# Softmax-denominator reshuffle moved on chip, w1 bf16 scratch kept in its natural layout, and earlier or re-queued loads for LN1, LN2 and the projection

A Trainium2 kernel in raw Bass for eight cores, reviewed for correctness before it was run.

## The reference

~~~python
import numpy as np
import jax
import jax.numpy as jnp
def _softmax(x, axis=-1):
    return jax.nn.softmax(x, axis=axis)
def _gelu(x):
    return jax.nn.gelu(x, approximate=True)
def _silu(x):
    return jax.nn.silu(x)
def _sigmoid(x):
    return jax.nn.sigmoid(x)
def _layernorm(x, axis=-1, eps=1e-5):
    m = jnp.mean(x, axis=axis, keepdims=True)
    v = jnp.var(x, axis=axis, keepdims=True)
    return (x - m) / jnp.sqrt(v + eps)
def _scatter_add(tgt, idx, src, axis=0):
    return tgt.at[idx].add(src)
def _segment_sum(src, seg, n):
    return jax.ops.segment_sum(src, seg, n)
kernel_name = 'mk_seq_preln_d1_jaxref_1024_a85a97'
def setup_inputs(seed: int = 0):
    np.random.seed(seed)
    _w = jnp.asarray
    def _L0_attn_setup():
        import jax, jax.numpy as jnp
        import numpy as np
        DIM = 1024
        NUM_HEADS = 16
        HEAD_DIM = DIM // NUM_HEADS
        SCALE = HEAD_DIM ** (-0.5)
        key = jax.random.key(seed)
        k1, k2, k3 = jax.random.split(key, 3)
        x = jax.random.normal(k1, (4, 2048, DIM), dtype=jnp.float32)
        w_qkv = jax.random.normal(k2, (DIM, 3 * DIM), dtype=jnp.float32) * DIM ** (-0.5)
        b_qkv = jnp.zeros((3 * DIM,), dtype=jnp.float32)
        w_proj = jax.random.normal(k3, (DIM, DIM), dtype=jnp.float32) * DIM ** (-0.5)
        b_proj = jnp.zeros((DIM,), dtype=jnp.float32)
        return {'x': x, 'w_qkv': w_qkv, 'b_qkv': b_qkv, 'w_proj': w_proj, 'b_proj': b_proj}
    _L0_attn_in = _L0_attn_setup()
    def _L0_ffn_setup():
        import jax, jax.numpy as jnp
        import numpy as np
        MANT_BITS = 8
        _PWL_X = jnp.linspace(-4.0, 4.0, 33, dtype=jnp.float32)
        _PWL_Y = 0.5 * _PWL_X * (1.0 + jax.lax.erf(_PWL_X / jnp.sqrt(jnp.float32(2.0))))
        def float2fix(x, mantissa_bits):
            s = jnp.float32(2.0 ** mantissa_bits)
            q = jnp.round(x * s) / s
            return x + jax.lax.stop_gradient(q - x)
        def pwlin_gelu_basic(x, mantissa_bits_in, mantissa_bits_out):
            xq = float2fix(x, mantissa_bits_in)
            y = jnp.interp(xq, _PWL_X, _PWL_Y)
            y = jnp.where(xq > 4.0, xq, jnp.where(xq < -4.0, jnp.float32(0.0), y))
            return float2fix(y, mantissa_bits_out)
        key = jax.random.key(seed)
        k_x, k_w1, k_b1, k_w2, k_b2 = jax.random.split(key, 5)
        dim, ff_dim = (1024, 4096)
        B, S = (32, 512)
        sc1 = 1.0 / np.sqrt(dim)
        sc2 = 1.0 / np.sqrt(ff_dim)
        return {'x': jax.random.normal(k_x, (B, S, dim), dtype=jnp.float32), 'w1': jax.random.uniform(k_w1, (dim, ff_dim), jnp.float32, -sc1, sc1), 'b1': jax.random.uniform(k_b1, (ff_dim,), jnp.float32, -sc1, sc1), 'w2': jax.random.uniform(k_w2, (ff_dim, dim), jnp.float32, -sc2, sc2), 'b2': jax.random.uniform(k_b2, (dim,), jnp.float32, -sc2, sc2)}
    _L0_ffn_in = _L0_ffn_setup()
    _d = {
        "L0_attn_x": _L0_attn_in["x"],
        "L0_attn_w_qkv": _L0_attn_in["w_qkv"],
        "L0_attn_b_qkv": _L0_attn_in["b_qkv"],
        "L0_attn_w_proj": _L0_attn_in["w_proj"],
        "L0_attn_b_proj": _L0_attn_in["b_proj"],
        "L0_ffn_w1": _L0_ffn_in["w1"],
        "L0_ffn_b1": _L0_ffn_in["b1"],
        "L0_ffn_w2": _L0_ffn_in["w2"],
        "L0_ffn_b2": _L0_ffn_in["b2"],
    }
    _x0 = _d["L0_attn_x"]
    _d["L0_attn_x"] = jax.random.normal(jax.random.fold_in(jax.random.key(seed), 1), (16, 2048, 1024), dtype=_x0.dtype)
    del _x0
    return _d
def reference(L0_attn_x, L0_attn_w_qkv, L0_attn_b_qkv, L0_attn_w_proj, L0_attn_b_proj, L0_ffn_w1, L0_ffn_b1, L0_ffn_w2, L0_ffn_b2):
    def _L0_attn_ref(x, w_qkv, b_qkv, w_proj, b_proj):
        import jax, jax.numpy as jnp
        import numpy as np
        DIM = 1024
        NUM_HEADS = 16
        HEAD_DIM = DIM // NUM_HEADS
        SCALE = HEAD_DIM ** (-0.5)
        b, n, c = x.shape
        qkv = x @ w_qkv + b_qkv
        qkv = qkv.reshape(b, n, 3, NUM_HEADS, HEAD_DIM)
        qkv = jnp.transpose(qkv, (2, 0, 3, 1, 4))
        q, k, v = (qkv[0], qkv[1], qkv[2])
        attn = jnp.einsum('bhqd,bhkd->bhqk', q, k) * SCALE
        attn = jax.nn.softmax(attn, axis=-1)
        out = jnp.einsum('bhqk,bhkd->bhqd', attn, v)
        out = jnp.transpose(out, (0, 2, 1, 3)).reshape(b, n, c)
        return out @ w_proj + b_proj
    def _L0_ffn_ref(x, w1, b1, w2, b2):
        import jax, jax.numpy as jnp
        import numpy as np
        MANT_BITS = 8
        _PWL_X = jnp.linspace(-4.0, 4.0, 33, dtype=jnp.float32)
        _PWL_Y = 0.5 * _PWL_X * (1.0 + jax.lax.erf(_PWL_X / jnp.sqrt(jnp.float32(2.0))))
        def float2fix(x, mantissa_bits):
            s = jnp.float32(2.0 ** mantissa_bits)
            q = jnp.round(x * s) / s
            return x + jax.lax.stop_gradient(q - x)
        def pwlin_gelu_basic(x, mantissa_bits_in, mantissa_bits_out):
            xq = float2fix(x, mantissa_bits_in)
            y = jnp.interp(xq, _PWL_X, _PWL_Y)
            y = jnp.where(xq > 4.0, xq, jnp.where(xq < -4.0, jnp.float32(0.0), y))
            return float2fix(y, mantissa_bits_out)
        h = jnp.einsum('bsd,df->bsf', x, w1) + b1
        h = float2fix(h, MANT_BITS)
        h = pwlin_gelu_basic(h, MANT_BITS, MANT_BITS)
        h = float2fix(h, MANT_BITS)
        out = jnp.einsum('bsf,fd->bsd', h, w2) + b2
        return float2fix(out, MANT_BITS)
    x = L0_attn_x
    x = x + _L0_attn_ref(_layernorm(x, axis=-1), L0_attn_w_qkv, L0_attn_b_qkv, L0_attn_w_proj, L0_attn_b_proj)
    x = x + _L0_ffn_ref(_layernorm(x, axis=-1), L0_ffn_w1, L0_ffn_b1, L0_ffn_w2, L0_ffn_b2)
    return x
~~~

## The kernel before

This version passed the check below.

Parts that the change does not touch are left out, as marked.

~~~python
import contextlib
import numpy as np
import concourse.bass as bass
import concourse.mybir as mybir
from concourse.bass_utils import run_bass_kernel_spmd
F32 = mybir.dt.float32
BF16 = mybir.dt.bfloat16
I32 = mybir.dt.int32
I16 = mybir.dt.int16
AF = mybir.ActivationFunctionType
ALU = mybir.AluOpType
AX = mybir.AxisListType
NSEQ = 2
S = 2048
D = 1024
FF = 4096
NDC = 8
NTT = 16
NPAIR = 8
NG = NSEQ * NPAIR
QB = 512
NQB = S // QB
NKT = S // 128
TB = 512
NB = NSEQ * S // TB
NHM = FF // 128
NHP = NHM // 2
SCALE = 64.0 ** -0.5
EPS = 1e-5
RSQ_MAGIC = 1597463007.0
GUARD = 60.0
class Sem:
    def __init__(self, es, nc, name):
        self.sem = es.enter_context(nc.semaphore(name))
        self.n = 0
    def bump(self, by):
        self.n += by
        return (self, self.n)
class Queue:
# ... lines 40 to 53 left out
    def do(self, toks, fn, inc=True):
# ... lines 55 to 57 left out
        return tok
    def dma(self, toks, sem, fn):
        ws = self.waits(toks)
        self.items.append((ws, fn, sem.sem, 16))
        return sem.bump(16)
    def wait(self, toks):
        self.items.append((self.waits(toks), None, None, 0))
    def run(self, e):
        for ws, fn, sem, by in self.items:
            for s, v in ws:
                e.wait_ge(s, v)
            if fn is not None:
                ins = fn(e)
                if sem is not None:
                    ins.then_inc(sem, by)
class Ring:
    def __init__(self, slots):
        self.free = [(k, ()) for k in slots]
    def take(self):
        return self.free.pop(0)
    def give(self, k, *toks):
        self.free.append((k, toks))
class Lane:
    def __init__(self, points, tasks):
        self.points = points
        self.tasks = list(tasks)
        self.done = 0
    def step(self, t):
        t += 1
        if t >= self.points[-1][0]:
            self.pump(1 << 30)
            return
        for (a, n), (b, m) in zip(self.points, self.points[1:]):
            if a < t <= b:
                self.pump(n + -(-(m - n) * (t - a) // (b - a)) - self.done)
    def pump(self, n):
        while n > 0 and self.tasks:
# ... lines 95 to 98 left out
            except StopIteration:
                self.tasks.pop(0)
def all_of(gen):
    for _ in gen:
        pass
def build():
    nc = bass.Bass("TRN2", target_bir_lowering=False, dynamic_dma_scratch_size=16384)
    def dram(name, shape, dt, kind):
        return nc.dram_tensor(name, shape, dt, kind=kind).ap()
    x = dram("x", [NSEQ, S, D], F32, "ExternalInput")
    wqkv = dram("wqkv", [D, 3 * D], F32, "ExternalInput")
    bqkv = dram("bqkv", [3 * D], F32, "ExternalInput")
    wproj = dram("wproj", [D, D], F32, "ExternalInput")
    bproj = dram("bproj", [D], F32, "ExternalInput")
    w1 = dram("w1", [D, FF], F32, "ExternalInput")
    b1 = dram("b1", [FF], F32, "ExternalInput")
    w2 = dram("w2", [FF, D], F32, "ExternalInput")
    b2 = dram("b2", [D], F32, "ExternalInput")
    ident = dram("ident", [128, 128], F32, "ExternalInput")
    out = dram("out", [NSEQ, S, D], F32, "ExternalOutput")
    x1s = dram("x1s", [NSEQ, S, D], F32, "Internal")
    attd = dram("attd", [NSEQ, NTT, 128, NPAIR, 128], BF16, "Internal")
    xnd = dram("xnd", [4, 128, NDC, QB], BF16, "Internal")
    w2d = dram("w2d", [NHM, 128, D], BF16, "Internal")
    w1d = dram("w1d", [NHM, 128, NDC * 128], BF16, "Internal")
    dena = dram("dena", [2, 4, 512], F32, "Internal")
    denb = dram("denb", [2, 2, 512], F32, "Internal")
    es = contextlib.ExitStack()
    with es:
        def sb(name, shape, dt, st=None):
            return (st or es).enter_context(nc.sbuf_tensor(name, shape, dt))
        def sem(name):
            return Sem(es, nc, name)
        identb = sb("identb", [128, 128], BF16)
        ones32 = sb("ones32", [128, 32], BF16)
        onesq = sb("onesq", [128, 128], BF16)
        bqt = sb("bqt", [128, 16], F32)
        b1t = sb("b1t", [128, 32], F32)
        c025 = sb("c025", [128, 1], F32)
        gb = sb("gb", [128, NG], F32)
        gm = sb("gm", [128, 4], F32)
        gmb = sb("gmb", [128, 2], BF16)
        bst = sb("bst", [128, 4, 12], F32)
        st2 = sb("st2", [128, 32, 2], F32)
        lnr = sb("lnr", [128, 32, 2], F32)
        nt = sb("nt", [128, 4, 4], F32)
        xin = sb("xin", [128, 3, 1024], F32)
# ... lines 146 to 149 left out
        esX.close()
        xn2 = sb("xn2", [128, 2, NDC, TB], BF16)
        pS = es.enter_context(nc.psum_tensor("pS", [128, 2, 1024], F32))
        pO = es.enter_context(nc.psum_tensor("pO", [128, 2, 512], F32))
        pF = es.enter_context(nc.psum_tensor("pF", [128, 2, 512], F32))
        esA = contextlib.ExitStack()
        xn = sb("xn", [128, NDC, S], BF16, esA)
        wqk = sb("wqk", [128, 2, 2, NDC, 128], BF16, esA)
        wv = sb("wv", [128, NDC, 512], BF16, esA)
        vt0 = sb("vt0", [128, NTT, 512], BF16, esA)
        lnst = sb("lnst", [128, 32, 2], F32, esA)
        bvbc = sb("bvbc", [128, 1024], F32, esA)
        sq = sb("sq", [128, 4, 512], BF16, esA)
        stg = sb("stg", [128, 2, NDC, 128], BF16, esA)
        vt1 = sb("vt1", [128, NTT, 512], BF16, esA)
        qp = sb("qp", [128, 3, S], BF16, esA)
        kp = sb("kp", [128, 3, S], BF16, esA)
        PT = sb("PT", [128, 6, 1024], BF16, esA)
        att = sb("att", [128, 3, 512], BF16, esA)
        ue = sb("ue", [128, 3, 512], F32, esA)
        de = sb("de", [128, 512], F32, esA)
        rb = sb("rb", [128, 512], F32, esA)
        dn = sb("dn", [128, 2, 4, 4], F32, esA)
        dr = sb("dr", [128, 2, 2, 4], F32, esA)
        bpbc = sb("bpbc", [128, 1024], F32, esA)
        pl = sb("pl", [128, 4, NPAIR, 128], BF16, esA)
        wpj = sb("wpj", [128, NDC, D], BF16, esA)
        xmore = sb("xmore", [128, 1024], F32, esA)
        vt = [vt0, vt1]
        esA.close()
        esB = contextlib.ExitStack()
        w1s = sb("w1s", [128, 5, NDC, 128], BF16, esB)
        w2b = sb("w2b", [128, NHM, D], BF16, esB)
        n16 = sb("n16", [128, 3, 1024], I16, esB)
        nf = sb("nf", [128, 2, 1024], I16, esB)
        g0 = sb("g0", [128, 2, 1024], F32, esB)
        g1 = sb("g1", [128, 2, 1024], F32, esB)
        gbuf0 = sb("gbuf0", [128, NHM, TB], BF16, esB)
        t32 = sb("t32", [128, 512], I32, esB)
        b2bc = sb("b2bc", [128, 1024], F32, esB)
        gbuf1 = sb("gbuf1", [128, NHM, TB], BF16, esB)
        xffn = sb("xffn", [128, 1024], F32, esB)
        gbuf = [gbuf0, gbuf1]
# ... lines 193 to 195 left out
        sc = Queue(sem("c_sc"))
        gp = Queue(sem("c_gp"))
        sy = Queue(sem("c_sy"))
        s_id = sem("s_id")
        s_c = sem("s_c")
        s_cp = sem("s_cp")
        t_id = gp.dma([], s_id, lambda e: e.dma_start(out=identb[:], in_=ident))
        def load_consts():
            for dst, src, kw in (
                (bqt[:], bqkv[0:2048].rearrange("(c q) -> q c", q=128), {"allow_slow_non_contiguous": True}),
                (bvbc[:], bqkv[2048:3072].partition_broadcast(128), {}),
            ):
                t = gp.dma([], s_c, lambda e, d=dst, s=src, k=kw: e.dma_start(out=d, in_=s, **k))
            return t
        def load_later():
            for dst, src, kw in (
# ... lines 212 to 215 left out
            ):
                t = gp.dma([], s_cp, lambda e, d=dst, s=src, k=kw: e.dma_start(out=d, in_=s, **k))
            return t
        ve.do([], lambda e: e.memset(ones32[:], 1.0), inc=False)
        ve.do([], lambda e: e.memset(onesq[:], 1.0 / 32.0), inc=False)
# ... lines 221 to 228 left out
        def load_wqk(g):
            p = g % NPAIR
            k = g % 2
            prev = wqk_last.get(g - 2)
            for i in range(2):
                wqk_tok[g] = gp.dma([prev], s_wqk[k], lambda e, k=k, i=i, p=p: e.dma_start(
                    out=wqk[:, k, i, :, :],
                    in_=wqkv[:, i * D + p * 128:i * D + (p + 1) * 128].rearrange("(c q) n -> q c n", q=128)))
# ... lines 237 to 248 left out
        xring = Ring(range(8))
        def x_load(src, ring, after=(), by=None):
            k, fr = ring.take()
            by, on = (gp, s_xlg) if by is gp else (sy, s_xl)
            tok = by.dma([*fr, *after], on[k], lambda e, k=k, src=src: e.dma_start(out=xslot[k], in_=src))
            return k, tok
        bcount = [0]
        def ln_stats(k, dst, toks):
            b = bcount[0] % 4
            bcount[0] += 1
# ... lines 259 to 262 left out
        def ln_rstd_parts(stat, dst, toks, mul):
# ... lines 264 to 276 left out
            return ve.do([t], lambda e: e.scalar_tensor_tensor(dst[:, :, 1], mean, -1.0, dst[:, :, 0],
                                                               ALU.mult, ALU.mult))
        def ln_rstd(stat, dst, toks, mul):
            parts = ln_rstd_parts(stat, dst, toks, mul)
            while True:
# ... lines 282 to 291 left out
        fring = Ring(range(2))
        def ln_apply(k, r, toks, eng, ring=None):
            j, fr = xtr.take()
            if eng is sc:
# ... lines 296 to 303 left out
        def add_bias(k, tt, toks):
# ... lines 305 to 307 left out
            xring.give(k, xb_tok[tt])
        def transposes(row, dst, dst_free, eng):
            j, tok = row
            f, fr = fring.take()
# ... lines 312 to 345 left out
        sq_free = [None] * 4
        def qk_tile(g, which, tb, eng):
            s, p = divmod(g, NPAIR)
            r, k = g % 3, g % 2
# ... lines 350 to 366 left out
            fring.give(f, t)
            q_tok[(g, which, tb)] = t
            i = sq_at[0] % 4
            sq_at[0] += 1
            sq_tok[i] = ve.do([t, sq_free[i]], lambda e: e.tensor_tensor(
                sq[:, i, :], dst[:, r, cols], dst[:, r, cols], ALU.mult))
        def guard_norm(which):
            f, fr = fring.take()
            for j in range(4):
                t = pe.do([*fr, sq_tok[j]], lambda e, j=j: e.matmul(
                    pF[32 * j:32 * j + 32, f, :], ones32[:], sq[:, j, :], start=True, stop=True,
                    tile_position=(0, 32 * j)), inc=(j == 3))
            for j in range(4):
                sq_free[j] = t
            t = ve.do([t], lambda e: e.tensor_reduce(gm[:, which:which + 1], pF[:, f, :], AX.X, ALU.max))
            fring.give(f, t)
            return t
        sq_at = [0]
        sq_tok = [None] * 4
        sq_free = [None] * 4
        def guard(g, gt):
            t = ve.do(gt, lambda e: e.tensor_tensor(gmb[:, 0:1], gm[:, 0:1], gm[:, 1:2], ALU.add))
            f, fr = fring.take()
            t = pe.do([t, *fr], lambda e: e.matmul(pF[:, f, 0:1], onesq[:], gmb[:, 0:1], start=True, stop=True))
            t = ve.do([t], lambda e: e.tensor_scalar(gm[:, 2:3], pF[:, f, 0:1], -0.5 * SCALE * 1.02, GUARD,
                                                     ALU.mult, ALU.add))
            fring.give(f, t)
            gb_tok[g] = ve.do([t], lambda e: e.tensor_scalar(gb[:, g:g + 1], gm[:, 2:3], 0.0, None, ALU.min))
        def qk_task(g):
            gt = []
            for which in (1, 0):
                for tb in range(4):
                    yield from qk_tile(g, which, tb, ve)
                    if which == 0 and g == NPAIR - 1:
                        load_xn(tb)
                at(2, lambda which=which: gt.append(guard_norm(which)))
            if 2 < g + 2 < NG:
                load_wqk(g + 2)
            at(7, lambda: guard(g, gt))
        def pe_last():
            return (pe.sem, pe.sem.n)
        def v_task(s, nb, tts):
            for tt in tts:
                f, fr = fring.take()
                for dc in range(NDC):
                    t = pe.do([*fr, wv_tok[(s, nb)], xn_tok[(s, tt)]], lambda e, dc=dc, f=f, tt=tt: e.matmul(
                        pF[:, f, :], xn[:, dc, tt * 128:(tt + 1) * 128], wv[:, dc, :],
                        start=(dc == 0), stop=(dc == NDC - 1)), inc=(dc == NDC - 1))
                    yield
                wv_last[(s, nb)] = qkv_last[s] = t
                free = att_last_pv.get((s - 1, nb))
                def ev(e, f=f, tt=tt):
                    return e.tensor_tensor(vt[nb][:, tt, :], pF[:, f, :], bvbc[:, nb * 512:(nb + 1) * 512], ALU.add)
                t = ve.do([t, t_const, free], ev)
                fring.give(f, t)
                v_tok[(s, nb, tt)] = t
                if tt == NTT - 1 and (s, nb) != (1, 1):
                    load_wv(*((s, 1) if nb == 0 else (1, 0)))
        s_sg = [sem("s_sg0"), sem("s_sg1")]
        s_xn = [sem(f"s_xn{i}") for i in range(4)]
        stg_tok = {}
        def ln1_task():
            def stats(gi):
                ks = [x_load(x[1, tt * 128:(tt + 1) * 128, :], xring) for tt in range(4 * gi, 4 * gi + 4)]
                yield
                for i, (k, tok) in enumerate(ks):
                    t = ln_stats(k, lnst[:, 16 + 4 * gi + i, :], [tok])
                    yield
                sl = slice(16 + 4 * gi, 20 + 4 * gi)
                return [k for k, _ in ks], ln_rstd(lnst[:, sl, :], lnr[:, sl, :], [t], 1.0)
            def put(row, tt):
                i = tt % 2
                t = transposes(row, stg[:, i, :, :], [stg_tok.get(tt - 2)], ve)
                stg_tok[tt] = sy.dma([t], s_sg[i], lambda e: e.dma_start(
                    out=xnd[tt // 4, :, :, tt % 4 * 128:tt % 4 * 128 + 128], in_=stg[:, i, :, :]))
            late = None
            for gi in range(4):
                ks, t = yield from stats(gi)
                yield
                for i, k in enumerate(ks):
                    tt = 4 * gi + i
                    row = ln_apply(k, lnr[:, 16 + tt, :], [t], ve)
                    yield
                    add_bias(k, tt, [row[1]])
                    yield
                    if late is not None:
                        put(*late)
                        yield
                    late = (row, tt)
            yield
            put(*late)
            yield
        def load_xn(tb):
            t = gp.dma([stg_tok[4 * tb + 2], stg_tok[4 * tb + 3], qkv_last[0]], s_xn[tb], lambda e: e.dma_start(
                out=xn[:, :, tb * 512:(tb + 1) * 512], in_=xnd[tb]))
            for i in range(4):
                xn_tok[(1, 4 * tb + i)] = t
        s_pl = [sem(f"s_pl{i}") for i in range(4)]
        plring = Ring(range(4))
        att_store = {}
        x1_tok = {}
        st_tok = {}
        proj_got = {}
        def proj_load(s, tt, ring):
            i, fr = plring.take()
            tl = sy.dma([*fr, *[att_store[(s * NPAIR + p, tt // 4)] for p in range(NPAIR)]], s_pl[i],
                        lambda e: e.dma_start(out=pl[:, i, :, :], in_=attd[s, tt]))
            if s == 0:
                k, tx = x_load(x[0, tt * 128:(tt + 1) * 128, :], ring)
                tx = gp.do([tx, t_later], lambda e: e.tensor_tensor(xslot[k], xslot[k], bpbc[:], ALU.add))
            else:
                k, tx = x_load(x1s[1, tt * 128:(tt + 1) * 128, :], ring, [xb_tok[tt]])
            proj_got[(s, tt)] = (i, tl, k, tx)
        def proj_ahead(s, n, ring):
            for tt in range(n):
                proj_load(s, tt, ring)
                yield
        def proj_task(s, tts, ahead, ring, banks, bring):
            for tt in tts:
                row = tt * 128
                i, tl, k, tx = proj_got.pop((s, tt))
                for nb in range(2):
                    f, fr = bring.take()
                    cols = slice(nb * 512, (nb + 1) * 512)
                    for dc in range(NDC):
                        t = pe.do([*fr, tl, t_later], lambda e, dc=dc, f=f, i=i, cols=cols: e.matmul(
                            banks[f], pl[:, i, dc, :], wpj[:, dc, cols],
                            start=(dc == 0), stop=(dc == NDC - 1)), inc=(dc == NDC - 1))
                        yield
                    t2 = ve.do([t, tx], lambda e, f=f, k=k, cols=cols: e.tensor_tensor(
                        xslot[k][:, cols], banks[f], xslot[k][:, cols], ALU.add))
                    bring.give(f, t2)
                plring.give(i, t)
                n = s * 16 + tt
                if s == 0:
                    st_tok[n] = ln_stats(k, st2[:, n, :], [t2])
                x1_tok[n] = sy.dma([t2], s_xs[k], lambda e, k=k, row=row: e.dma_start(
                    out=x1s[s, row:row + 128, :], in_=xslot[k]))
                ring.give(k, x1_tok[n], st_tok.get(n))
                if tt + ahead < NTT:
                    proj_load(s, tt + ahead, ring)
        xn2_tok = {}
        w1_last = {}
        rstd_tok = {}
        def ln2_rstd(b):
            sl = slice(4 * b, 4 * b + 4)
            rstd_tok[b] = yield from ln_rstd_parts(st2[:, sl, :], lnr[:, sl, :],
                                                   [st_tok[4 * b + i] for i in range(4)], 256.0)
        def ln2_load(n, ring):
            s, tt = divmod(n, NTT)
            return x_load(x1s[s, tt * 128:(tt + 1) * 128, :], ring, [x1_tok[n]], gp)
        def ln2_put(b, i, row):
            xn2_tok[(b, i)] = transposes(row, xn2[:, b % 2, :, i * 128:(i + 1) * 128],
                                         [w1_last.get(b - 2), *t_xext], ve)
        def ln2_block(b, ring):
            visits = [4 * b + i + 4 * u for i in range(4) for u in ((0, 2) if 2 <= b < 6 else (0,))]
            side = ln2_rstd(b + 1) if 2 <= b < NB - 1 else iter(())
            got, late = {visits[0]: ln2_load(visits[0], ring)}, None
            yield
            for i, n in enumerate(visits):
                if i + 1 < len(visits):
                    got[visits[i + 1]] = ln2_load(visits[i + 1], ring)
                k, tok = got.pop(n)
                if n // 4 == b:
                    if late is not None:
                        ln2_put(b, *late)
                    next(side, None)
                    late = (n % 4, ln_apply(k, lnr[:, n, :], [rstd_tok[b], tok], sc, ring))
                else:
                    st_tok[n] = ln_stats(k, st2[:, n, :], [tok])
                    ring.give(k, st_tok[n])
                yield
            all_of(side)
            ln2_put(b, *late)
        def ln2_task(b, eng, ring):
            s, tb = divmod(b, 4)
            all_of(ln2_rstd(b))
            t = rstd_tok[b]
            late = None
            yield
            for i in range(5):
                if i < 4:
                    row = tb * TB + i * 128
                    k, tok = x_load(x1s[s, row:row + 128, :], ring, [x1_tok[4 * b + i]])
                    yield
                if late is None:
                    yield
                else:
                    ln2_put(b, i - 1, late)
                    yield
                if i < 4:
                    late = ln_apply(k, lnr[:, 4 * b + i, :], [t, tok], eng, ring)
                    yield
        later = {}
        clock = [0]
        def at(dt, fn):
            later.setdefault(clock[0] + dt, []).append(fn)
        s_da, s_dl, s_db, s_rb = (sem(n) for n in ("s_da", "s_dl", "s_db", "s_rb"))
        s_at = [sem(f"s_at{i}") for i in range(3)]
        exp_tok = {}
        sfree = [None, None]
        pfree = [None] * 6
        ofree = [None]
        tail_n = [0]
        tail_mul = [None] * 3
        rb_free = [None]
        kcount = [0]
        def emit_qk(g, qb, kts, base):
            s, p = divmod(g, NPAIR)
            r = g % 3
            for i, kt in enumerate(kts):
                n = base + i
                sl = n % 2
                need = [q_tok[(g, 0, qb)], q_tok[(g, 1, kt // 4)], sfree[sl]]
                pe.do(need, lambda e, kt=kt, sl=sl: e.matmul(
                    pS[:, sl, 0:512], kp[0:64, r, kt * 128:(kt + 1) * 128], qp[0:64, r, qb * QB:(qb + 1) * QB],
                    start=True, stop=True, skip_group_check=True), inc=False)
                t = pe.do([], lambda e, kt=kt, sl=sl: e.matmul(
                    pS[:, sl, 512:1024], kp[64:128, r, kt * 128:(kt + 1) * 128],
                    qp[64:128, r, qb * QB:(qb + 1) * QB], start=True, stop=True, skip_group_check=True))
                att_last_qk[g] = t
                pl_ = n % 6
                t = sc.do([t, gb_tok[g], pfree[pl_]], lambda e, sl=sl, pl_=pl_: e.activation(
                    PT[:, pl_, :], pS[:, sl, :], AF.Exp, bias=gb[:, g:g + 1], scale=SCALE))
                sfree[sl] = t
                exp_tok[(g, qb, kt)] = (t, pl_)
        def emit_pv(g, qb, kts):
            s, p = divmod(g, NPAIR)
            nb, h = divmod(2 * p, 8)
            got = [exp_tok.pop((g, qb, kt)) for kt in kts]
            for kt, (t, pl_) in zip(kts, got):
                need = [t, v_tok[(s, nb, kt)], ofree[0] if kt == 0 else None]
                for j in range(4):
                    c = (h + j % 2) * 64 + j // 2 * 32
# ... lines 601 to 609 left out
                        PT[:, pl_, j % 2 * 512:(j % 2 + 1) * 512], start=(kt == 0), stop=(kt == NKT - 2),
                        skip_group_check=True, tile_position=(0, 32 * j)), inc=(j == 3))
                pfree[got[i][1]] = pfree[got[i + 1][1]] = t
            att_last_pv[(s, nb)] = t
            if kts[-1] == NKT - 1:
                emit_tail(g, qb, t)
        def emit_tail(g, qb, t_pv):
            s, p = divmod(g, NPAIR)
            n = tail_n[0]
            tail_n[0] += 1
            d, u, a = n % 2, n % 3, n % 3
            st = {}
            ve.do([t_pv, tail_mul[u]], lambda e: e.tensor_copy(ue[:, u, :], pO[:, 0, :]), inc=False)
            t = ve.do([de_free[0]], lambda e: e.tensor_copy(de[:], pO[:, 1, :]))
            ofree[0] = t
            de_free[0] = st["a"] = sy.dma([t], s_da, lambda e: e.dma_start(out=dena[d], in_=de[0:128:32, :]))
            def step1():
                st["l"] = sy.dma([st["a"]], s_dl, lambda e: e.dma_start(
                    out=dn[:, d, :, :], in_=dena[d].rearrange("j (q c) -> q j c", c=4)))
            def step2():
                t = ve.do([st["l"]], lambda e: e.tensor_tensor(
                    dr[:, d, :, :], dn[:, d, 0:2, :], dn[:, d, 2:4, :], ALU.add))
                t = ve.do([t], lambda e: e.reciprocal(dr[:, d, :, :], dr[:, d, :, :]))
                st["b"] = sy.dma([t], s_db, lambda e: e.dma_start(
                    out=denb[d].rearrange("h (q c) -> q h c", c=4), in_=dr[:, d, :, :]))
            def step3():
                for i in range(2):
                    st["rb"] = sy.dma([st["b"], rb_free[0]], s_rb, lambda e, i=i: e.dma_start(
                        out=rb[64 * i:64 * i + 64, :], in_=denb[d].unsqueeze(1).broadcast_to((2, 32, 512))))
            def step4():
                t = ve.do([st["rb"], at_free[a]], lambda e: e.tensor_tensor(
                    att[:, a, :], ue[:, u, :], rb[:], ALU.mult))
                tail_mul[u] = rb_free[0] = t
                at_free[a] = att_store[(g, qb)] = sy.dma([t], s_at[a], lambda e: e.dma_start(
                    out=attd[s, 4 * qb:4 * qb + 4, :, p, :].rearrange("t q n -> q t n"),
                    in_=att[:, a, :].rearrange("q (t n) -> q t n", n=128)))
            at(2, step1)
            at(7, step2)
            at(9, step3)
            at(16, step4)
        de_free = [None]
        at_free = [None] * 3
        def tick():
            for fn in later.pop(clock[0], []):
                fn()
            clock[0] += 1
        load_wv(0, 0)
        load_wqk(0)
        t_const = load_consts()
        s_wd = sem("s_wd")
        w1d_tok = [None]
        def cast_w1(hm):
            w1d_tok[0] = gp.dma([], s_wd, lambda e: e.dma_start(
                out=w1d[hm].rearrange("q (c n) -> q c n", n=128),
                in_=w1[:, hm * 128:(hm + 1) * 128].rearrange("(c q) n -> q c n", q=128)))
        s_wd2 = sem("s_wd2")
        w2d_tok = [None]
        def cast_w2(c):
            w2d_tok[0] = gp.dma([], s_wd2, lambda e: e.dma_start(out=w2d[c], in_=w2[c * 128:(c + 1) * 128, :]))
        x_got = {}
        def first_load(tt):
            if tt < NTT:
                x_got[tt] = x_load(x[0, tt * 128:(tt + 1) * 128, :], xring, [wv_tok[(0, 0)]] if tt == 4 else [])
        first_tok = {}
        def first_stats(tt):
            k, tok = x_got[tt]
            first_tok[tt] = ln_stats(k, lnst[:, tt, :], [tok])
            if tt % 4 == 3:
                sl = slice(tt - 3, tt + 1)
                first_tok[tt // 4, "r"] = ln_rstd_sqrt(lnst[:, sl, :], lnr[:, sl, :], [first_tok[tt]])
        def first_apply(tt):
            row = ln_apply(x_got[tt][0], lnr[:, tt, :], [first_tok[tt // 4, "r"], x_got[tt][1]], sc, xring)
            first_load(tt + 8)
            return row
        for tt in range(8):
            first_load(tt)
        for tt in range(4):
            first_stats(tt)
        row = first_apply(0)
        for gi in range(5):
            for i in range(4):
                tt = 4 * gi + i
                if tt + 4 < NTT:
                    first_stats(tt + 4)
                if gi > 0:
                    all_of(v_task(0, 0, (tt - 4,)))
                if gi < 4:
                    late = row
                    if i < 3:
                        row = first_apply(tt + 1)
                    xn_tok[(0, tt)] = transposes(late, xn[:, :, tt * 128:(tt + 1) * 128], [], sc)
            if gi > 0:
                all_of(qk_tile(0, 1, gi - 1, sc))
                all_of(qk_tile(0, 0, gi - 1, sc))
            if gi < 3:
                row = first_apply(4 * gi + 4)
        guard(0, [guard_norm(1), guard_norm(0)])
        gp.wait([x_got[NTT - 1][1]])
        load_wqk(1)
        load_wqk(2)
        t_later = load_later()
        s_w1 = [sem(f"s_w1{i}") for i in range(5)]
        s_w2 = sem("s_w2")
        w1ring = Ring(range(5))
        w1_tok = {}
        w2_tok = []
        w_over = []
        def load_w1(i):
            if i >= NB * NHM:
                return
            k, fr = w1ring.take()
            w1_tok[i] = (sy.dma([*fr, w1d_tok[0], *w_over], s_w1[k], lambda e, k=k, i=i: e.dma_start(
                out=w1s[:, k, :, :], in_=w1d[i % NHM].rearrange("q (c n) -> q c n", n=128))), k)
        def ffn_start():
            at(8, over)
            yield
        def over():
            w_over.extend([pe_last(), (ve.sem, ve.sem.n), (sc.sem, sc.sem.n), stg_tok[14], stg_tok[15]])
            for i in range(5):
                load_w1(i)
        def load_w2():
            c = len(w2_tok)
            if c < NHM:
                w2_tok.append(gp.dma([*w_over, w2d_tok[0]], s_w2, lambda e: e.dma_start(
                    out=w2b[:, c, :], in_=w2d[c])))
        PAIR = 4 * NKT // 2
        lanes = [
            Lane([(5, 0), (22, 66), (6 * PAIR - 1, 576)],
                 [qk_task(1), v_task(0, 1, range(0, 4)), qk_task(2), v_task(0, 1, range(4, 8)),
                  qk_task(3), v_task(0, 1, range(8, 12)), qk_task(4), v_task(0, 1, range(12, 16)),
                  qk_task(5), qk_task(6), qk_task(7)]),
            Lane([(PAIR // 2, 0), (6 * PAIR - 32, 74)], [ln1_task()]),
            Lane([(6 * PAIR + 3, 0), (8 * PAIR - 8, 192)], [v_task(1, 0, range(16)), qk_task(8)]),
        ]
        t_xext = []
        for n in range(NG * PAIR):
            g, m = divmod(n, PAIR)
            qb, j = divmod(m, NKT // 2)
            if n >= PAIR and n % 6 == 0:
                c = (n - PAIR) // 6
                if c < NHM:
                    cast_w1(c)
                elif c < 2 * NHM:
                    cast_w2(c - NHM)
            if n == PAIR:
                t_b1 = ve.do([t_later], lambda e: e.tensor_scalar(b1t[:], b1t[:], 256.0, None, ALU.mult))
            if n == 6 * PAIR:
                t_xext = [t for k, toks in xring.free if k >= 4 for t in toks]
                xring.free = [(k, toks) for k, toks in xring.free if k < 4]
            if n == 8 * PAIR:
                def pj(*tts):
                    return proj_task(0, tts, 3, xring, [pF[:, i, :] for i in range(2)], fring)
                lanes.append(Lane([(8 * PAIR, 0), (NG * PAIR - 3, 576 + 256 + 7)], [
                    qk_task(9), proj_ahead(0, 3, xring), qk_task(10), v_task(1, 1, range(0, 4)), pj(0),
                    qk_task(11), v_task(1, 1, range(4, 8)), pj(1),
                    qk_task(12), v_task(1, 1, range(8, 12)), pj(2), v_task(1, 1, range(12, 16)),
                    qk_task(13), pj(3, 4), qk_task(14), pj(5, 6), qk_task(15), ffn_start(),
                    pj(7, 8, 9, 10, 11, 12, 13, 14, 15), proj_ahead(1, 3, xring)]))
            if n == 14 * PAIR + 8:
                lanes.append(Lane([(n, 0), (NG * PAIR - 2, 28)], [ln2_task(0, ve, xring), ln2_task(1, ve, xring)]))
            if w_over and n % 2 == 0:
                load_w2()
            emit_qk(g, qb, (2 * j, 2 * j + 1), 2 * n)
            tick()
            if n % 2:
                for lane in lanes:
                    lane.step(n)
                prev = (g, qb, range(2 * j - 2, 2 * j + 2))
            elif n:
                emit_pv(*prev)
        emit_pv(*prev)
        t_att_sc = (sc.sem, sc.sem.n)
        s_b2 = sem("s_b2")
        oring = Ring([])
        for i in range(2):
            oring.give(i, ofree[0])
        t_b2 = []
        def load_b2():
            t = sy.dma([(ve.sem, ve.sem.n)], s_b2, lambda e: e.dma_start(
                out=b2bc[:], in_=b2.partition_broadcast(128)))
            t_b2.append(ve.do([t], lambda e: e.tensor_scalar(b2bc[:], b2bc[:], 256.0, None, ALU.mult)))
        n_tok = {}
        u_tok = {}
        nf_tok = {}
        gel_tok = {}
        m_tok = {}
        w2_last = {}
# ... lines 797 to 800 left out
        def w1_step(k):
            b, hp = divmod(k, NHP)
            sl = k % 2
            nb3 = k % 3
            nts = []
            for h in range(2):
                hm = 2 * hp + h
                wt, wk = w1_tok[k * 2 + h]
                for dc in range(NDC):
                    t = pe.do([wt, n_tok.get(k - 2), *[xn2_tok[(b, i)] for i in range(4)], t_att_sc],
                              lambda e, dc=dc, h=h, wk=wk: e.matmul(
                                  pS[:, sl, h * 512:(h + 1) * 512], w1s[:, wk, dc, :], xn2[:, b % 2, dc, :],
                                  start=(dc == 0), stop=(dc == NDC - 1)), inc=(dc == NDC - 1))
                    yield
                w1ring.give(wk, t)
                w1_last[b] = t
                load_w1(k * 2 + h + 5)
                nt_ = sc.do([t, m_tok.get(k - 3), t_b1], lambda e, h=h, hm=hm: e.activation(
                    n16[:, nb3, h * 512:(h + 1) * 512], pS[:, sl, h * 512:(h + 1) * 512], AF.Identity,
                    bias=b1t[:, hm:hm + 1], scale=1.0))
                if h == 0 and k > 0:
                    gelu_step(k - 1)
# ... lines 823 to 835 left out
        def act_step(k):
# ... lines 837 to 840 left out
            t = ve.do([t], lambda e: e.scalar_tensor_tensor(nf[:, i, :], g0[:, i, :], 256.0, g1[:, i, :],
                                                            ALU.mult, ALU.add))
            m_tok[k] = ve.do([t, w2_last.get(b - 2), t_att_sc, *t_gbuf], lambda e: e.tensor_copy(
                gbuf[b % 2][:, 2 * hp:2 * hp + 2, :], nf[:, i, :].rearrange("q (h n) -> q h n", n=TB)))
# ... lines 845 to 883 left out
        NST = NB * NHP
# ... lines 885 to 892 left out
        for k in range(NST + 18):
# ... lines 894 to 930 left out
            if k == NST:
                gelu_step(k - 1)
                act_step(k - 1)
        gp.wait(list(out_toks.values()))
        block = es.enter_context(nc.Block())
        @block.sync
# ... lines 937 to 974 left out
~~~

## The change

The change shortens the attention tail. The four denominator rows go straight from `de` into a 16-partition `dn` by SBUF-to-SBUF DMA, are summed and inverted in place, and the later steps run a few ticks sooner. The bf16 copy of w1 keeps its [D, FF] layout so the cast is contiguous, and the blocking moves to the load. LN1 and LN2 fetch their next rows ahead of use. Projection loads of the second sequence move to the GpSimd queue with their own semaphores, and the look-ahead for the first sequence drops to two so that the four row slots suffice.

~~~diff
--- before.py
+++ after.py
@@ -119,10 +119,9 @@
     x1s = dram("x1s", [NSEQ, S, D], F32, "Internal")
     attd = dram("attd", [NSEQ, NTT, 128, NPAIR, 128], BF16, "Internal")
     xnd = dram("xnd", [4, 128, NDC, QB], BF16, "Internal")
     w2d = dram("w2d", [NHM, 128, D], BF16, "Internal")
-    w1d = dram("w1d", [NHM, 128, NDC * 128], BF16, "Internal")
-    dena = dram("dena", [2, 4, 512], F32, "Internal")
+    w1d = dram("w1d", [D, FF], BF16, "Internal")
     denb = dram("denb", [2, 2, 512], F32, "Internal")
     es = contextlib.ExitStack()
     with es:
         def sb(name, shape, dt, st=None):
@@ -168,10 +167,9 @@
         att = sb("att", [128, 3, 512], BF16, esA)
         ue = sb("ue", [128, 3, 512], F32, esA)
         de = sb("de", [128, 512], F32, esA)
         rb = sb("rb", [128, 512], F32, esA)
-        dn = sb("dn", [128, 2, 4, 4], F32, esA)
-        dr = sb("dr", [128, 2, 2, 4], F32, esA)
+        dn = sb("dn", [16, 4, 32], F32, esA)
         bpbc = sb("bpbc", [128, 1024], F32, esA)
         pl = sb("pl", [128, 4, NPAIR, 128], BF16, esA)
         wpj = sb("wpj", [128, NDC, D], BF16, esA)
         xmore = sb("xmore", [128, 1024], F32, esA)
@@ -425,24 +423,28 @@
         s_sg = [sem("s_sg0"), sem("s_sg1")]
         s_xn = [sem(f"s_xn{i}") for i in range(4)]
         stg_tok = {}
         def ln1_task():
-            def stats(gi):
-                ks = [x_load(x[1, tt * 128:(tt + 1) * 128, :], xring) for tt in range(4 * gi, 4 * gi + 4)]
-                yield
-                for i, (k, tok) in enumerate(ks):
-                    t = ln_stats(k, lnst[:, 16 + 4 * gi + i, :], [tok])
-                    yield
-                sl = slice(16 + 4 * gi, 20 + 4 * gi)
-                return [k for k, _ in ks], ln_rstd(lnst[:, sl, :], lnr[:, sl, :], [t], 1.0)
+            def loads(gi):
+                return [x_load(x[1, tt * 128:(tt + 1) * 128, :], xring) for tt in range(4 * gi, 4 * gi + 4)]
             def put(row, tt):
                 i = tt % 2
                 t = transposes(row, stg[:, i, :, :], [stg_tok.get(tt - 2)], ve)
                 stg_tok[tt] = sy.dma([t], s_sg[i], lambda e: e.dma_start(
                     out=xnd[tt // 4, :, :, tt % 4 * 128:tt % 4 * 128 + 128], in_=stg[:, i, :, :]))
+            ahead = loads(0)
             late = None
+            yield
+            yield
             for gi in range(4):
-                ks, t = yield from stats(gi)
+                ks = [k for k, _ in ahead]
+                for i, (k, tok) in enumerate(ahead):
+                    t = ln_stats(k, lnst[:, 16 + 4 * gi + i, :], [tok])
+                    yield
+                sl = slice(16 + 4 * gi, 20 + 4 * gi)
+                t = ln_rstd(lnst[:, sl, :], lnr[:, sl, :], [t], 1.0)
+                if gi < 3:
+                    ahead = loads(gi + 1)
                 yield
                 for i, k in enumerate(ks):
                     tt = 4 * gi + i
                     row = ln_apply(k, lnr[:, 16 + tt, :], [t], ve)
@@ -461,25 +463,27 @@
                 out=xn[:, :, tb * 512:(tb + 1) * 512], in_=xnd[tb]))
             for i in range(4):
                 xn_tok[(1, 4 * tb + i)] = t
         s_pl = [sem(f"s_pl{i}") for i in range(4)]
+        s_plg = [sem(f"s_plg{i}") for i in range(4)]
         plring = Ring(range(4))
         att_store = {}
         x1_tok = {}
         st_tok = {}
         proj_got = {}
         def proj_load(s, tt, ring):
             i, fr = plring.take()
-            tl = sy.dma([*fr, *[att_store[(s * NPAIR + p, tt // 4)] for p in range(NPAIR)]], s_pl[i],
+            by, on = (gp, s_plg) if s else (sy, s_pl)
+            tl = by.dma([*fr, *[att_store[(s * NPAIR + p, tt // 4)] for p in range(NPAIR)]], on[i],
                         lambda e: e.dma_start(out=pl[:, i, :, :], in_=attd[s, tt]))
             if s == 0:
                 k, tx = x_load(x[0, tt * 128:(tt + 1) * 128, :], ring)
                 tx = gp.do([tx, t_later], lambda e: e.tensor_tensor(xslot[k], xslot[k], bpbc[:], ALU.add))
             else:
-                k, tx = x_load(x1s[1, tt * 128:(tt + 1) * 128, :], ring, [xb_tok[tt]])
+                k, tx = x_load(x1s[1, tt * 128:(tt + 1) * 128, :], ring, [xb_tok[tt]], gp)
             proj_got[(s, tt)] = (i, tl, k, tx)
-        def proj_ahead(s, n, ring):
-            for tt in range(n):
+        def proj_ahead(s, tts, ring):
+            for tt in tts:
                 proj_load(s, tt, ring)
                 yield
         def proj_task(s, tts, ahead, ring, banks, bring):
             for tt in tts:
@@ -542,27 +546,29 @@
             s, tb = divmod(b, 4)
             all_of(ln2_rstd(b))
             t = rstd_tok[b]
             late = None
+            def load(i):
+                return x_load(x1s[s, tb * TB + i * 128:tb * TB + (i + 1) * 128, :], ring, [x1_tok[4 * b + i]])
+            ahead = load(0)
             yield
             for i in range(5):
                 if i < 4:
-                    row = tb * TB + i * 128
-                    k, tok = x_load(x1s[s, row:row + 128, :], ring, [x1_tok[4 * b + i]])
-                    yield
-                if late is None:
-                    yield
-                else:
+                    k, tok = ahead
+                if i < 3:
+                    ahead = load(i + 1)
+                yield
+                if late is not None:
                     ln2_put(b, i - 1, late)
-                    yield
+                yield
                 if i < 4:
                     late = ln_apply(k, lnr[:, 4 * b + i, :], [t, tok], eng, ring)
                     yield
         later = {}
         clock = [0]
         def at(dt, fn):
             later.setdefault(clock[0] + dt, []).append(fn)
-        s_da, s_dl, s_db, s_rb = (sem(n) for n in ("s_da", "s_dl", "s_db", "s_rb"))
+        s_dl, s_db, s_rb = (sem(n) for n in ("s_dl", "s_db", "s_rb"))
         s_at = [sem(f"s_at{i}") for i in range(3)]
         exp_tok = {}
         sfree = [None, None]
         pfree = [None] * 6
@@ -621,18 +627,18 @@
             st = {}
             ve.do([t_pv, tail_mul[u]], lambda e: e.tensor_copy(ue[:, u, :], pO[:, 0, :]), inc=False)
             t = ve.do([de_free[0]], lambda e: e.tensor_copy(de[:], pO[:, 1, :]))
             ofree[0] = t
-            de_free[0] = st["a"] = sy.dma([t], s_da, lambda e: e.dma_start(out=dena[d], in_=de[0:128:32, :]))
-            def step1():
-                st["l"] = sy.dma([st["a"]], s_dl, lambda e: e.dma_start(
-                    out=dn[:, d, :, :], in_=dena[d].rearrange("j (q c) -> q j c", c=4)))
+            for j in range(4):
+                st["l"] = sy.dma([t, dn_free[0]], s_dl, lambda e, j=j: e.dma_start(
+                    out=dn[:, j, :], in_=de[32 * j:32 * j + 1, :].rearrange("o (q c) -> o q c", c=32)))
+            de_free[0] = st["l"]
             def step2():
                 t = ve.do([st["l"]], lambda e: e.tensor_tensor(
-                    dr[:, d, :, :], dn[:, d, 0:2, :], dn[:, d, 2:4, :], ALU.add))
-                t = ve.do([t], lambda e: e.reciprocal(dr[:, d, :, :], dr[:, d, :, :]))
-                st["b"] = sy.dma([t], s_db, lambda e: e.dma_start(
-                    out=denb[d].rearrange("h (q c) -> q h c", c=4), in_=dr[:, d, :, :]))
+                    dn[:, 0:2, :], dn[:, 0:2, :], dn[:, 2:4, :], ALU.add))
+                t = ve.do([t], lambda e: e.reciprocal(dn[:, 0:2, :], dn[:, 0:2, :]))
+                dn_free[0] = st["b"] = sy.dma([t], s_db, lambda e: e.dma_start(
+                    out=denb[d].rearrange("h (q c) -> q h c", c=32), in_=dn[:, 0:2, :]))
             def step3():
                 for i in range(2):
                     st["rb"] = sy.dma([st["b"], rb_free[0]], s_rb, lambda e, i=i: e.dma_start(
                         out=rb[64 * i:64 * i + 64, :], in_=denb[d].unsqueeze(1).broadcast_to((2, 32, 512))))
@@ -642,13 +648,13 @@
                 tail_mul[u] = rb_free[0] = t
                 at_free[a] = att_store[(g, qb)] = sy.dma([t], s_at[a], lambda e: e.dma_start(
                     out=attd[s, 4 * qb:4 * qb + 4, :, p, :].rearrange("t q n -> q t n"),
                     in_=att[:, a, :].rearrange("q (t n) -> q t n", n=128)))
-            at(2, step1)
-            at(7, step2)
-            at(9, step3)
-            at(16, step4)
+            at(6, step2)
+            at(8, step3)
+            at(14, step4)
         de_free = [None]
+        dn_free = [None]
         at_free = [None] * 3
         def tick():
             for fn in later.pop(clock[0], []):
                 fn()
@@ -657,12 +663,11 @@
         load_wqk(0)
         t_const = load_consts()
         s_wd = sem("s_wd")
         w1d_tok = [None]
-        def cast_w1(hm):
+        def cast_w1(c):
             w1d_tok[0] = gp.dma([], s_wd, lambda e: e.dma_start(
-                out=w1d[hm].rearrange("q (c n) -> q c n", n=128),
-                in_=w1[:, hm * 128:(hm + 1) * 128].rearrange("(c q) n -> q c n", q=128)))
+                out=w1d[c * 32:(c + 1) * 32, :], in_=w1[c * 32:(c + 1) * 32, :]))
         s_wd2 = sem("s_wd2")
         w2d_tok = [None]
         def cast_w2(c):
             w2d_tok[0] = gp.dma([], s_wd2, lambda e: e.dma_start(out=w2d[c], in_=w2[c * 128:(c + 1) * 128, :]))
@@ -718,9 +723,10 @@
             if i >= NB * NHM:
                 return
             k, fr = w1ring.take()
             w1_tok[i] = (sy.dma([*fr, w1d_tok[0], *w_over], s_w1[k], lambda e, k=k, i=i: e.dma_start(
-                out=w1s[:, k, :, :], in_=w1d[i % NHM].rearrange("q (c n) -> q c n", n=128))), k)
+                out=w1s[:, k, :, :],
+                in_=w1d[:, i % NHM * 128:(i % NHM + 1) * 128].rearrange("(c q) n -> q c n", q=128))), k)
         def ffn_start():
             at(8, over)
             yield
         def over():
@@ -737,9 +743,9 @@
             Lane([(5, 0), (22, 66), (6 * PAIR - 1, 576)],
                  [qk_task(1), v_task(0, 1, range(0, 4)), qk_task(2), v_task(0, 1, range(4, 8)),
                   qk_task(3), v_task(0, 1, range(8, 12)), qk_task(4), v_task(0, 1, range(12, 16)),
                   qk_task(5), qk_task(6), qk_task(7)]),
-            Lane([(PAIR // 2, 0), (6 * PAIR - 32, 74)], [ln1_task()]),
+            Lane([(PAIR // 2, 0), (6 * PAIR - 32, 70)], [ln1_task()]),
             Lane([(6 * PAIR + 3, 0), (8 * PAIR - 8, 192)], [v_task(1, 0, range(16)), qk_task(8)]),
         ]
         t_xext = []
         for n in range(NG * PAIR):
@@ -757,17 +763,17 @@
                 t_xext = [t for k, toks in xring.free if k >= 4 for t in toks]
                 xring.free = [(k, toks) for k, toks in xring.free if k < 4]
             if n == 8 * PAIR:
                 def pj(*tts):
-                    return proj_task(0, tts, 3, xring, [pF[:, i, :] for i in range(2)], fring)
-                lanes.append(Lane([(8 * PAIR, 0), (NG * PAIR - 3, 576 + 256 + 7)], [
-                    qk_task(9), proj_ahead(0, 3, xring), qk_task(10), v_task(1, 1, range(0, 4)), pj(0),
+                    return proj_task(0, tts, 2, xring, [pF[:, i, :] for i in range(2)], fring)
+                lanes.append(Lane([(8 * PAIR, 0), (NG * PAIR - 3, 576 + 256 + 5)], [
+                    qk_task(9), proj_ahead(0, (0, 1), xring), qk_task(10), v_task(1, 1, range(0, 4)), pj(0),
                     qk_task(11), v_task(1, 1, range(4, 8)), pj(1),
                     qk_task(12), v_task(1, 1, range(8, 12)), pj(2), v_task(1, 1, range(12, 16)),
                     qk_task(13), pj(3, 4), qk_task(14), pj(5, 6), qk_task(15), ffn_start(),
-                    pj(7, 8, 9, 10, 11, 12, 13, 14, 15), proj_ahead(1, 3, xring)]))
+                    pj(7, 8, 9, 10, 11, 12, 13, 14, 15), proj_ahead(1, (0, 1), xring)]))
             if n == 14 * PAIR + 8:
-                lanes.append(Lane([(n, 0), (NG * PAIR - 2, 28)], [ln2_task(0, ve, xring), ln2_task(1, ve, xring)]))
+                lanes.append(Lane([(n, 0), (NG * PAIR - 5, 28)], [ln2_task(0, ve, xring), ln2_task(1, ve, xring)]))
             if w_over and n % 2 == 0:
                 load_w2()
             emit_qk(g, qb, (2 * j, 2 * j + 1), 2 * n)
             tick()
@@ -777,8 +783,9 @@
                 prev = (g, qb, range(2 * j - 2, 2 * j + 2))
             elif n:
                 emit_pv(*prev)
         emit_pv(*prev)
+        all_of(proj_ahead(1, (2,), xring))
         t_att_sc = (sc.sem, sc.sem.n)
         s_b2 = sem("s_b2")
         oring = Ring([])
         for i in range(2):
~~~

## The check

The check is the build for the chip, then a run in the instruction-level simulator with its race detector on. The run must end, and the outputs must be finite and agree with the reference within bounds. The ways it can end:

A. it passes
B. a data race: two accesses to the same memory (SBUF, PSUM or DRAM) that nothing orders, a PSUM bank conflict among them
C. a semaphore race: a wait that different increments can meet, or an increment or clear that is not ordered with a wait and can change what the wait sees
D. deadlock or hang: instructions wait on each other for ever, whether the build finds the cycle, the simulator stops, or the run times out
E. NaN or inf turns up in an output or on the way
F. wrong values: finite, but they differ from the reference by more than the check allows
G. a read of memory that was never written or still holds another tile's data, or an access out of bounds
H. the build refuses the kernel: no space, an operand or instruction that the hardware rules do not allow, or a check of the builder such as low-precision accumulation
I. the chip stops the program with an error

## The review, before the run

**Denominator buffers.** Each tail issues four DMAs on `s_dl`. The last token equals the sum of all increments (64 per tail), so the wait in `step2` needs all four.
- `de` is rewritten only after `de_free[0] = st["l"]`, so all four reads are done.
- `dn` is now single-buffered. Its next writers wait on `[t, dn_free[0]]`, and `dn_free[0]` is the DMA that reads the reciprocals out.

**Is `dn_free` set before the next tail is built?** A tail emitted in iteration n0 sees clock n0+1, so `at(6, step2)` fires at n0+7. The next tail comes at n0+8.
- The last pair is tighter. Tail 62 is emitted in iteration 504 at clock 505, so `step2` fires at 511, the final loop tick. Tail 63 is built after that tick at clock 512.
- One tick more would have missed; six holds.

**`rb` and `denb`.** `step3` runs at n0+9, and the previous tail's `step4` has set `rb_free` by n0+7. For tail 63 the clocks are 520 against 519.
- `denb[d]` is rewritten two tails later. VectorE has by then passed the `step4` that waited for the `rb` load, so the order is transitive.

**Shapes.** The destination `dn[:, j, :]` is [16,32] and the source is [1,16,32]. The passing version already pairs `rb` [64,512] with a [2,32,512] source, so two sides with equal element counts need not have the same shape.
- The source names one partition in dim 0 and steps only inside its row.
- `denb` written as `q h c` with c=32 gives [16,2,32], matching `dn[:, 0:2, :]`. Head pairing (0,2), (1,3) is unchanged.

**SBUF space and aliasing.** `dn` grows from 192 to 512 bytes including the old `dr`, moving later phase-A tensors by 320 bytes. From the visible declarations phase A ends at 177920, below phase B's 178176.
- `wpj` ends at 173824, still inside `gbuf1` (to 174080). `xmore` still overlaps only `gbuf1` and `xffn`. No new alias pair appears.

**w1d.** 32 casts of 32 rows cover all 1024 rows. `load_w1` reads column block `i % NHM` as `q c n`, the order the matmul expects. `over` is built at iteration 474, after the last cast at 218, so `w1d_tok[0]` is the full count.

**Row slots.** LN1 holds four current and four prefetched slots, exactly eight, and nothing else takes from `xring` then. Its lane pumps everything at n=159, before the slots from 4 up are retired at 192. The point count 70 against 71 real yields is harmless.
- Afterwards four slots remain: projection holds two and `ln2_task` at most two.
- The LN2 lane drains at n=507, the projection lane at 509. The extra `proj_ahead(1, (2,), xring)` then makes three held, as before.

**Tokens needed at build time.** The projection lane has 576+256+5 yields.
- `ln2_task(1)` starts at n=483 with target 755; pj(7) finishes after 707, so `st_tok[7]` and `x1_tok[7]` exist.
- `att_store[(15,0)]` is set at 503 and first used at 509.
- `guard(13)` fires at 415, before group 13 starts at 416. `guard(15)` at 473 precedes `over` at 474.

**GpSimd loads.** `s_plg[i]` and `s_xlg[k]` are separate from the sync-queue semaphores, and slot reuse waits on ring tokens. Every wait names work already queued, so in-order queues cannot form a cycle.
- The x load still waits for `xb_tok[tt]`, and the `attd` load for all eight pairs.

**Numerics.** The add and reciprocal are the same arithmetic in place. Every row of `de` is written by the full-tile copy.

**Least trusted.** The hidden definition of `s_xlg`, now indexed by slots 0–3 earlier than before, and the SBUF-to-SBUF DMA with a one-partition source.

A 86%, B 4%, C 1%, D 1%, E 1%, F 2%, G 1%, H 3%, I 1%

Forecast: A

## The result

The version passed the check. It also gave the right result on a Trainium2 chip.

## Why

Two outcomes are shown: the check passed, and the output on a Trainium2 chip was right. The slips below were not run; they follow from the code.

**Single-buffered `dn`.** The four loads wait on `[t, dn_free[0]]`, and `dn_free[0]` is the DMA that stores the reciprocals to `denb`. The guard works only if `step2` of one tail has been built before the next tail reads `dn_free[0]`.
- A loop tail is built in iteration n0, a multiple of 8, after `tick()`, with the clock at n0+1. `at(6, step2)` fires at n0+7. The next tail comes at n0+8.
- The last tail is built after the loop, at clock 512. The tail before it was built in iteration 504, so its `step2` fires at 511, the last loop tick.
- With `at(7, step2)` that call would fall at 512, after the last tail had taken an older token. The new loads could then overwrite `dn` before the sum read it (not run).

**Four DMAs on `s_dl`.** `st["l"]` keeps the last token, so the wait stands for all 64 increments of the tail. Later increments cannot fill the count. The next tail's loads wait on `dn_free[0]`, which lies behind the sum and so behind this wait. The same token, as `de_free[0]`, protects `de`. A token taken after the first of the four would have left at least three loads unguarded (not run).

**`rb` and `denb`.** `step3` fires at n0+9, and the previous tail's `step4` at n0+7, so `rb_free[0]` is already new. For the last pair the ticks are 520 and 519. `denb[d]` returns two tails later; by then VectorE has passed the `step4` that waited for the `rb` load.

**Layout.** The load puts element 32q+c of row 32j of `de` at `dn[q, j, c]`, and the store uses the same `(q c)` split with `c=32`. The source keeps one partition in dim 0 and steps only along its row. The Trainium skill's page "DMA: Bandwidth & Descriptors" says that later steps stay inside the partition's row, which is what this pattern needs.

**Slots of `xring`.** `take` does `self.free.pop(0)`, so one slot too many stops the build.
- LN1 holds four slots and prefetches four, which is all eight. Its lane drains at iteration 159, before slots 4 and up retire at 192.
- Afterwards four remain: two for the projection and two for `ln2_task`. Keeping look-ahead 3 beside the new LN2 prefetch would have needed five (not run).
- The third load for the second sequence, `proj_ahead(1, (2,), xring)`, comes after the loop, when LN2 has drained at 507.

**Tokens read at build time.** `ln2_task(1)` starts at iteration 483. The projection lane stands earlier in the list and has reached 755 yields there, past the 707 that tile 7 needs. `att_store[(15, 0)]` is set at 503, and `proj_ahead(1, (0, 1), xring)` starts at 509.

**`w1d`.** The 32 casts write 32 rows each, all 1024. `load_w1` waits on `w1d_tok[0]`, read when `over` runs at 474, after the last cast. Its `q c n` view gives the blocks the matmul reads.

**Queue change.** The second sequence's projection loads use `s_plg` and `s_xlg`, so the two queues do not count on one semaphore.

**Not settled.** Several helpers are left out above, among them `ln_apply`, `add_bias` and the sizes of `s_xlg`. The pass shows that they are adequate, not by what margin.

## On a chip

The usual gap between simulator and chip is narrowed for this version by the reported right result on a Trainium2 chip. It leaves open whether other timings would behave the same; the code's waits argue that they would, and the Trainium skill's page on DMA says that only the full semaphore increment means the data has landed, which is what `st["l"]` waits for.

## The review in hindsight

The forecast was right. The step that decided it was following the tick numbers to the end of the program: "Tail 62 is emitted in iteration 504 at clock 505, so `step2` fires at 511, the final loop tick. Tail 63 is built after that tick at clock 512." The steady state has one more tick of room; only the tail after the loop shows how tight 6 is.

The slot count was equally useful, since an empty ring fails at build.

One number is wrong. The review says "after the last cast at 218". The casts run only when `n % 6 == 0`, so the first is at 36 and the last of the 32 at 222. Nothing depends on it, because `over` is at 474.

One argument is short. "so the wait in `step2` needs all four" does not say why the next tail's loads cannot help to reach the count. Their wait on `dn_free[0]` closes that.

## What to carry to other kernels

When a change makes a double buffer single and the code that frees it is scheduled by ticks, compare the tick that sets the free token with the tick that reads it, and do so for the last trip outside the loop as well as for the steady state. When several DMAs share one semaphore, check that the wait is for the full sum of the DMAs it counts and that no later DMA on it can start before those have landed. When a prefetch is added, recount every holder of the ring's slots at the busiest moment.
